# A change to a kernel

A Trainium2 kernel in raw Bass. Each change is traced through the code before it is run; then its result is given, and at the end why.

## The inputs

From the reference program:

~~~python
kernel_name = 'mk_vit_tower_d4_tok_img768_r4_b3973d'
~~~

The reference program's inputs, by name, type and shape:

~~~text
x: float32 [16, 3, 96, 96]
L0_tok_W: float32 [192, 768]
L0_tok_b: float32 [192]
L0_tok_pos: float32 [1, 36, 192]
L0_attn_W_attn: float32 [192, 576]
L0_attn_b_attn: float32 [576]
L0_attn_W_proj: float32 [192, 192]
L0_attn_b_proj: float32 [192]
L0_ffn_router_w: float32 [192, 8]
L0_ffn_router_b: float32 [8]
L0_ffn_w1: float32 [8, 192, 512]
L0_ffn_w2: float32 [8, 192, 512]
L0_ffn_w3: float32 [8, 512, 192]
L1_attn_qkv_w: float32 [576, 192]
L1_attn_proj_w: float32 [192, 192]
L1_attn_proj_b: float32 [192]
L1_ffn_qkv_w: float32 [192, 2304]
L1_ffn_qkv_b: float32 [2304]
L1_ffn_q_norm_w: float32 [64]
L1_ffn_q_norm_b: float32 [64]
L1_ffn_k_norm_w: float32 [64]
L1_ffn_k_norm_b: float32 [64]
L1_ffn_wg_w: float32 [192, 10]
L1_ffn_wg0_w: float32 [192, 2]
L1_ffn_wg1_w: float32 [192, 2]
L1_ffn_proj_w: float32 [768, 192]
L1_ffn_proj_b: float32 [192]
L2_attn_gamma: float32 [192]
L2_attn_beta: float32 [192]
L2_attn_w_qkv: float32 [192, 2304]
L2_attn_w_out: float32 [768, 192]
L2_attn_b_out: float32 [192]
L2_ffn_w_router: float32 [8, 192]
L2_ffn_expert_bias: float32 [8]
L2_ffn_Wg: float32 [8, 384, 192]
L2_ffn_Wu: float32 [8, 384, 192]
L2_ffn_Wd: float32 [8, 192, 384]
L2_ffn_sg: float32 [384, 192]
L2_ffn_su: float32 [384, 192]
L2_ffn_sd: float32 [192, 384]
L3_attn_Wq: float32 [192, 192]
L3_attn_bq: float32 [192]
L3_attn_Wk: float32 [192, 192]
L3_attn_bk: float32 [192]
L3_attn_Wv: float32 [192, 192]
L3_attn_bv: float32 [192]
L3_attn_Wo: float32 [192, 192]
L3_attn_bo: float32 [192]
L3_ffn_router_w: float32 [16, 192]
L3_ffn_w1: float32 [192, 3072]
L3_ffn_w2: float32 [3072, 192]
~~~

## The kernel

This version passes the check below. Parts that the changes do not touch are left out, as marked.

~~~python
from contextlib import ExitStack
import numpy as np
import concourse.bass as bass
from concourse import mybir
ALU = mybir.AluOpType
ACT = mybir.ActivationFunctionType
F32 = mybir.dt.float32
F32R = mybir.dt.float32r
BF16 = mybir.dt.bfloat16
X = mybir.AxisListType.X
B, N, C = 16, 36, 192
NC_ = 2
# ... lines 13 to 27 left out
        self.name, self.hg, self.dim, self.slot, self.stride = name, heads_of_group, dim, slot, stride
        self.ng = 12 // heads_of_group
        self.fq = heads_of_group * dim
        self.fv = heads_of_group * slot
        self.rows = heads_of_group * stride
        self.tm, self.rope, self.qk_norm = token_major, rope, qk_norm
        self.mask, self.gated, self.double_ln = mask, gated, double_ln
        self.v0 = self.ng * 2 * self.fq
        self.width = self.v0 + self.ng * self.fv
        self.vparts = self.ng * self.fv // 384
        self.vpieces = 4 * self.vparts
        self.units = 2 * self.ng
        self.paired = dim == 16
        self.lag = 2 if qk_norm else 1 if token_major else 0
        self.txs = 3 if qk_norm else 2
        self.first_out = max(self.ng + self.lag + 4, self.units + 1 if token_major else 0)
    def unit(self, u):
        return u % self.ng, u // self.ng
class Moe:
    def __init__(self, name, slots, chunks, up, act, experts, topk, owner, lag):
        self.name, self.slots, self.chunks, self.up, self.act = name, slots, chunks, up, act
        self.experts, self.topk, self.owner, self.lag = experts, topk, owner, lag
        self.gated = {"l0f": 7, "l2f": 11, "l3f": 17}[name]
        self.rings = 1 if name == "l0f" else 2
        self.bank = 0 if up else 2
        self.per = chunks * 2
        self.units = slots * self.per
        self.width = chunks * 128 * (2 if up else 1)
    def unit(self, u):
        return u // self.per, u // self.chunks % 2, u % self.chunks
    def expert(self, u):
        s, _, ch = self.unit(u)
        return self.owner[s * self.chunks + ch]
    def weighted(self, u):
        return self.expert(u) < self.experts
    def at(self, i):
        n = i - (self.units - 2 * self.per)
        if n < 0:
            return i
        half, slot, ch = n // (2 * self.chunks), n // self.chunks % 2, n % self.chunks
        return self.units - 2 * self.per + slot * self.per + half * self.chunks + ch
    def place(self, u):
        return next(i for i in range(self.units) if self.at(i) == u)
    def half_end(self, j):
        return self.units - (1 - j) * 2 * self.chunks
    def run(self, i):
        return sum(self.starts_run(v) for v in range(i + 1)) - 1
    def starts_run(self, i):
        u, before = self.at(i), self.at(i - 1) if i else 0
        return i == 0 or (self.expert(u), self.unit(u)[1]) != (self.expert(before), self.unit(before)[1])
A0 = Attn("l0a", 3, 16, 32, N, True, rope=True, mask="causal")
A1 = Attn("l1f", 2, 64, 64, N, True, qk_norm=True, gated=True)
A2 = Attn("l2a", 2, 64, 64, N, False, double_ln=True)
A3 = Attn("l3a", 3, 16, 32, N, False, mask="band")
ATTNS = [A0, A1, A2, A3]
M0 = Moe("l0f", 8, 4, True, ACT.Silu, 8, 1, [s for s in range(8) for _ in range(4)], 12)
M2 = Moe("l2f", 9, 3, True, ACT.Silu, 8, 2, [e for e in [8, *range(8)] for _ in range(3)], 17)
M3 = Moe("l3f", 6, 4, False, ACT.Gelu_apprx_tanh, 16, 8,
         list(range(8)) + [8 + e for e in range(8) for _ in range(2)], 22)
MOES = [M2, M3]
A0.then, A1.then, A2.then, A3.then = None, None, M2, M3
UNIT0 = {a.name: sum(x.units for x in ATTNS[:i]) for i, a in enumerate(ATTNS)}
TM0 = {A0.name: 0, A1.name: A0.units}
V0 = {a.name: sum(2 * x.vpieces for x in ATTNS[:i]) for i, a in enumerate(ATTNS)}
MU0 = {m.name: sum(x.units for x in MOES[:i]) for i, m in enumerate(MOES)}
MS0 = {m.name: sum(x.slots for x in MOES[:i]) for i, m in enumerate(MOES)}
SG0 = {M2.name: 0}
AM0 = {m.name: sum(x.weighted(u) for x in MOES[:i] for u in range(x.units)) for i, m in enumerate(MOES)}
SLOTS = [(m, s) for m in MOES for s in range(m.slots)]
RING = 2
E0, T0, S0, RING0 = 8, 12, 128, 4
# ... lines 99 to 104 stand in the diff
PARTS = 9
WG_ = 1024
GRP = 14
STAGES = [("attn", A0), ("sorted", None), ("grid", None), ("attn", A1), ("attn", A2), ("moe", M2), ("attn", A3), ("moe", M3)]
XT1_N = [2 * sum(1 for k, a in STAGES[:i] if a is not A2) for i in range(len(STAGES))]
XT0_N = [2 * sum(1 for k, a in STAGES[:i] if k != "attn" or a.tm) for i in range(len(STAGES))]
PADDED = [A0, A1, A3]
ROUTER = {"l0f": (0, 8), "l2f": (2, 8), "l3f": (3, 16)}
LN0 = [2 * i + 2 * sum(1 for k, a in STAGES[:i] if k == "attn" and a.double_ln) for i in range(len(STAGES))]
TAKEN = [2 * sum(1 for k, _ in STAGES[:i] if k == "attn") for i in range(len(STAGES) + 1)]
YN = [sum(1 for k, _ in STAGES[:i] if k not in ("moe", "sorted")) for i in range(len(STAGES) + 1)]
XV_N = {"l0a": 0, "l1f": 1, "l2a": 2, "l3a": 3}
CONSTS = ["ident", "posb", "bias0", "mh", "rope", "masks", "bias", "gb", "qn", "ebias", "wr0", "wr1", "wr2", "wr3", "sel"]
def pieces(a, i):
    n = 4 if a.tm else 3
    i -= 1 if a is A2 else 0
    return range(a.vpieces * (i - 1) // n, a.vpieces * i // n) if 1 <= i <= n else ()
def value_bank(a, j, p):
    return (2 if a is A2 and j else 4 + 2 * j) + p % 2
W2 = [(0, 1536, 2304), (1, 1536, 2304), (1, 0, 768), (0, 0, 768), (0, 768, 1536), (1, 768, 1536)]
def w2_needed(col):
    return next(2 * (i // 2 + 1) for i, (_, lo, hi) in enumerate(W2) if lo <= col < hi)
def second_half(stage, a):
    return {A0: 3, A1: 4, A2: None, A3: 3}[a]
def slot_index(m, s):
    return MS0[m.name] + s
def slot_before(m, s):
    n = slot_index(m, s)
    return max((i for i in range(n) if SLOTS[i][1] % RING == s % RING), default=None)
def slot_uses(m, s):
    return sum(SLOTS[i][1] % RING == s % RING for i in range(slot_index(m, s) + 1))
def units_through(n):
    return sum(SLOTS[i][0].per for i in range(n + 1))
def downs_through(n):
    m, s = SLOTS[n]
    return MU0[m.name] + max(m.place(u) for u in range(s * m.per, (s + 1) * m.per)) + 1
def mixed(m, i):
    return AM0[m.name] + sum(m.weighted(m.at(v)) for v in range(i + 1))
def bass_vit_tower(nc, t, out):
    with ExitStack() as ctx:
        def sb(name, shape, dt=F32):
            return ctx.enter_context(nc.sbuf_tensor(name, shape, dt))
        def over(name, shape, dt=F32R):
            with ExitStack() as place:
                return place.enter_context(nc.sbuf_tensor(name, shape, dt))
        def sem(name):
            return ctx.enter_context(nc.semaphore(name))
        PS = ctx.enter_context(nc.psum_tensor("PS", [128, 8, 512], F32))
        PSF = PS[:, :, :].rearrange("p b n -> p (b n)")
        OB = PS[:, 6:8, 0:HN // 2]
        def FB(j, part):
            return PS[:, 4 + 2 * j + part, 0:HN]
        def Y(g):
            return PS[0:TP, (2, 2, 3, 0, 0, 1)[g], (g % TAU % 2) * C:(g % TAU % 2 + 1) * C]
        H = sb("H", [TP, NG, C])
        XN = sb("XN", [TP, NG, 256])
        XT = sb("XT", [128, NC_, B * N])
        W2H = over("W2H", [128, NC_, A2.width])
        ACC = sb("ACC", [128, NG, C])
        BIG = sb("BIG", [128, TOKF * B * N])
        OT = sb("OT", [128, 6 * B * N])
        WTOK = OT[:, 0:TOKF * C].rearrange("p (k f) -> p k f", k=TOKF)
        X2H = over("X2H", [128, NC_, B * VW])
        MIX = sb("MIX", [128, NC_ * B * VW])
        XV = MIX[:, :].rearrange("k (c n) -> k c n", c=NC_)
        st = sb("st", [TP, NG, 6])
        mv = sb("mv", [TP, NG, 2])
        var = sb("var", [TP, NG])
        rstd = sb("rstd", [TP, NG])
        oidx = sb("oidx", [128, T0 - E0], mybir.dt.int32)
        cst = sb("cst", [128, 128])
# ... lines 176 to 236 left out
        XS = OT[:, 0:2 * S0 * T0].rearrange("p (c n) -> p c n", c=2)
# ... lines 238 to 246 left out
        POS = scratch0(176, NG * RANKS, TP).rearrange("p (n g) -> p n g", n=RANKS)
# ... lines 248 to 281 left out
        PTT = over("PTT", [128, T0, B * N])
# ... lines 283 to 288 left out
        XNS = over("XNS", [TP, NG, 384])
        YS = over("YS", [128, T0, 2 * C])
        AH = [sb(f"AH{r}", [128, HN], F32R) for r in range(PARTS)]
        AL = [sb(f"AL{r}", [128, HN], F32R) for r in range(PARTS)]
        S = {n: sem(n) for n in (
# ... lines 294 to 307 left out
            "m0_const", "m0_xhi", "m0_xlo", "m0_mask", "m0_rank", "m0_picked", "m0_gathered", "m0_xs", "m0_diag", "m0_post",
            "m0_post_sb", "m0_back", "m0_index", "m0_up", "m0_sg", "m0_h", "m0_turned", "m0_ht", "m0_down", "m0_yhi", "m0_ylo",
# ... lines 310 to 313 left out
        m0_over = [sem(f"m0_over{r}") for r in range(T0 - E0)]
# ... lines 315 to 439 left out
        def _(pe):
# ... lines 441 to 532 left out
                    mm(FB(j, 0), W[:, 0:128], hi, start=first, stop=False)
                    mm(FB(j, 0), W[:, 256:384], hi, start=False, stop=False)
                    mm(FB(j, 1), both, hi, start=first, stop=False)
                    mm(FB(j, 0), W[:, 0:128], lo, start=False, stop=final)
                    mm(FB(j, 1), both, lo, start=False, stop=final).then_inc(S["w3_done"], 1)
                def by_tokens(j):
                    f1, f2 = summed(m, j, 0), summed(m, j, 1)
                    pe.wait_ge(S["f_sb"], 2 * mi + j + 1)
                    pe.wait_ge(S["f2_sb"], 2 * mi + j + 1)
                    for tau in range(TAU):
                        bank, o = 4 + 2 * j + tau // 2, tau % 2 * C
                        rows = slice(tau * TP, (tau + 1) * TP)
                        tr(PS[0:TP, bank, o:o + 128], f1[:, rows], cst[:, :])
                        last = mm(PS[0:TP, bank, o + 128:o + C], f2[:, rows], sel[:, 24:], start=True, stop=True)
                    last.then_inc(S["ysum_ready"], 1)
                for u in range(m.units + m.lag):
                    if u < m.units:
                        hidden(u)
                    if u == 0:
                        router(*ROUTER[m.name], stage, 0)
                    if u == 1:
                        if m is M3:
                            keep_clock(11, 7, WH[0][:, 0, :])
                        turn(stage, 1)
                    if u == 3:
                        router(*ROUTER[m.name], stage, 1)
                    if u == m.gated:
                        turn_weights()
                    if m.up and 1 <= u - m.gated < 9:
                        spread_both(u - m.gated - 1)
                    if not m.up and 0 <= u - m.lag + 4 < m.units and m.starts_run(u - m.lag + 4):
                        spread_run(u - m.lag + 4)
                    if u >= m.lag:
                        down(u - m.lag)
                    if u - m.lag == m.half_end(0) + 2:
                        by_tokens(0)
                if stage + 1 < len(STAGES):
                    keep_clock(14, 0, WH[0][:, 0, :])
                    turn(stage + 1, 0)
                by_tokens(1)
            def sorted_experts(stage):
                def gather(n):
                    for g in range(NG):
                        pe.wait_ge(S["m0_picked"], NG * n + g + 1)
                        for part, c in ((0, 0), (1, 0), (2, 1)):
                            last = mm(PS[:, GATHER[n] + c, 0:HID0], XNS[:, g, 128 * part:128 * (part + 1)], PM[:, n % 2, g, :],
                                      start=(g == 0 and part != 1), stop=(g == NG - 1 and part != 0), skip_group_check=True)
                    last.then_inc(S["m0_gathered"], 1)
                def ranks():
                    pe.wait_ge(S["m0_mask"], 1)
                    pe.wait_ge(S["m0_const"], 16)
                    mask = rl[0:TP, 3, 0:NG * E0].rearrange("p (g e) -> p g e", g=NG)
                    mm(PS[:, 5, 0:NG * E0], const0("above", 128, TP), rl[0:TP, 3, 0:NG * E0], start=True, stop=False,
                       skip_group_check=True)
                    for g in range(NG - 1):
                        mm(PS[:, 5, (g + 1) * E0:NG * E0].rearrange("p (n e) -> p n e", e=E0), const0("ones", 128, TP),
                           mask[:, g:g + 1, :].to_broadcast([TP, NG - 1 - g, E0]), start=False, stop=(g == NG - 2),
                           skip_group_check=True)
                    for g in range(NG):
                        last = mm(PS[:, 6, 0:E0], const0("ones", 128, TP), mask[:, g, :], start=(g == 0), stop=(g == NG - 1))
                    last.then_inc(S["m0_rank"], 1)
                def positions():
                    pe.wait_ge(S["m0_diag"], 1)
                    pe.wait_ge(S["m0_xs"], 4)
                    for g in range(NG):
                        last = mm(PS[:, 6 + g // TAU, g % TAU * TP:(g % TAU + 1) * TP], const0("ones", 128, TP), DIAG[:, g, :],
                                  start=True, stop=True)
                    last.then_inc(S["m0_post"], 1)
                def up(i):
                    if i < E0:
                        pe.wait_ge(m0_in[i % RING0], 32 * (i // RING0 + 1))
# ... lines 604 to 610 stand in the diff
                    w = GU[i % RING0].rearrange("p (c f) -> p c f", c=2)
                    for k in range(2):
                        for c in range(2):
                            last = mm(PS[:, up_bank(i) + k, 0:HID0], XS[:, c, i * S0:(i + 1) * S0], w[:, c, k * HID0:(k + 1) * HID0],
                                      start=(c == 0), stop=(c == 1))
                    last.then_inc(S["m0_up"], 1)
# ... lines 617 to 623 stand in the diff
                        last = tr(PS[:, 4 + i % 2, k * 128:(k + 1) * 128], HB0[i % 2][:, k * 128:(k + 1) * 128], cst[:, :])
                    last.then_inc(S["m0_turned"], 1)
                def down(i):
                    pe.wait_ge(S["m0_ht"], i + 1)
                    if i < 2:
                        pe.wait_ge(S["m0_post_sb"], 1)
                    else:
                        pe.wait_ge(S["m0_ylo"], i - 1)
                    for k in range(HID0 // 128):
                        last = mm(PS[:, 6 + i % 2, 0:C], HT0[i % 2][:, k * 128:(k + 1) * 128], WD[i % RING0][:, k * C:(k + 1) * C],
                                  start=(k == 0), stop=(k == HID0 // 128 - 1))
                    last.then_inc(S["m0_down"], 1)
                def back(j):
                    pe.wait_ge(S["m0_ht"], T0)
                    if j:
                        pe.wait_ge(S["m0_ylo"], T0)
                    for i in range(T0):
                        pe.wait_ge(S["m0_ylo"], i + 1)
                        pe.wait_ge(S["m0_back"], i + 1)
                        for tau in range(TAU):
                            g = TAU * j + tau
                            for part in range(2):
                                last = mm(PS[0:TP, 4 + 2 * j + tau // 2, tau % 2 * C:(tau % 2 + 1) * C],
                                          PTT[:, i, g * TP:(g + 1) * TP], YS[:, i, part * C:(part + 1) * C],
                                          start=(i == 0 and part == 0 and tau != 1), stop=(i == T0 - 1 and part == 1),
                                          skip_group_check=True)
                    last.then_inc(S["m0_sum"], 1)
                turn(stage, 1)
                for j in range(2):
                    router(*ROUTER["l0f"], stage, j)
# ... lines 654 to 662 stand in the diff
                        positions()
                    if 0 <= i - 1 < T0:
                        turn_hidden(i - 1)
                    if 0 <= i - 2 < T0:
                        down(i - 2)
                for j in range(2):
                    back(j)
                turn(stage + 1, 0)
            def attention(a, stage):
                u0 = UNIT0[a.name]
                W, P2 = wqkv[a.name], wp[a.name]
                def gate_logits(pairs):
                    if 4 in pairs:
                        wait_xv(a, 1)
                    for i in pairs:
                        for c in range(NC_):
                            last = mm(PS[:, 0, i * GRP:(i + 1) * GRP], XV[0:CB[c], c, 2 * i * VW:2 * (i + 1) * VW],
                                      wr[1][0:CB[c], c, :], start=(c == 0), stop=(c == NC_ - 1))
                    return last
                def token_major(u):
                    g, j = a.unit(u)
                    if u >= 1:
                        if a.qk_norm:
                            pe.wait_ge(S["tm_taken"], u)
                        else:
                            pe.wait_ge(S["tm_done"], TM0[a.name] + u)
                    if g == 0:
                        wait_xt(stage, j)
                    for tau in range(TAU):
                        for c in range(NC_):
                            last = mm(PSF[0:TP, 1024 + tau * 2 * a.fq:1024 + (tau + 1) * 2 * a.fq],
                                      tile(XT[0:CB[c], c, 0:B * N], j, tau),
                                      W[0:CB[c], c, g * 2 * a.fq:(g + 1) * 2 * a.fq],
                                      start=(c == 0), stop=(c == NC_ - 1))
                    last.then_inc(S["tm_ready"], 1)
                def split_products(o, pairs):
                    for n, (w, x) in enumerate(pairs):
                        last = mm(o, w, x, start=(n == 0), stop=(n == len(pairs) - 1))
                    return last
                def qk(u):
                    g, j = a.unit(u)
                    U = u0 + u
                    if a.tm:
                        pe.wait_ge(S["tm_done"], TM0[a.name] + u + 1)
                    if a.gated and u == 0:
                        pe.wait_ge(S["r_shift"], 2)
                    if u >= 1:
                        pe.wait_ge(S["q_sb"], U)
                        pe.wait_ge(S["k_sb"], U)
                    for k in range(2):
                        if a.paired and a.tm:
                            for tau in range(TAU):
                                for r in range(2):
                                    o = (2 * tau + k) * VW
                                    last = mm(PS[VW * r:VW * (r + 1), k, tau * TP // 2:(tau + 1) * TP // 2].rearrange("f (i m) -> f i m", m=NB),
                                              TX[u % a.txs][:, o:o + VW],
                                              cst[0:TP, 0:TP].rearrange("p (i r m) -> p r i m", r=2, m=NB)[:, r],
                                              start=True, stop=True)
                        elif a.paired:
                            wide = VW if k == 0 else a.fq
                            for r in range(2):
                                for c in range(NC_):
                                    off = (2 * g + k) * a.fq
                                    last = mm(PS[VW * r:VW * r + wide, k, 0:HN // 2].rearrange("f (b n) -> f b n", n=N),
                                              W[0:CB[c], c, off:off + wide], xv_half(c, j, CB[c])[:, r:HB:2, :],
                                              start=(c == 0), stop=(c == NC_ - 1))
                        elif a is A2:
                            o = (2 * g + k) * a.fq
                            if u == 0 and k == 0:
                                pe.wait_ge(S["y_taken"], TAKEN[stage])
                            pe.wait_ge(S["w2_lo"], w2_needed(o))
                            last = split_products(PS[:, k, 0:HN].rearrange("f (b n) -> f b n", b=HB), [
# ... lines 735 to 916 left out
                mm(PS[:, 7, 0:HN], WTOK[:, n, 0:128], BIG[:, 0:HN], start=True, stop=True)
            pe.wait_ge(S["in_first"], 16 * FIRST)
            turn(0, 0)
            for i, (kind, arg) in enumerate(STAGES):
                if kind == "moe":
                    moe(arg, i)
                elif kind == "sorted":
                    sorted_experts(i)
                elif kind == "attn":
                    attention(arg, i)
                else:
                    grid_attention(i)
        @block.scalar
        def _(act):
            activation = nc.scalar.activation
            def x2_high(k, j):
                for c in range(NC_):
                    act.wait_ge(S["x2_made"], 2 * j + c + 1)
                    activation(x2(2 * c, j), x2_full(c, j), ACT.Copy).then_inc(S["x2_hi"], 1)
            def w2_split(n):
                if n == 0:
                    act.wait_ge(in_w2[0], 48)
                if n == 2:
                    act.wait_ge(in_w2[1], 48)
                if n == 3:
                    act.wait_ge(S["tm_sum"], A1.units)
                if n == 4:
                    act.wait_ge(in_w2[2], 48)
                c, lo, hi = W2[n]
                activation(w2_high(c, lo, hi), wqkv["l2a"][:, c, lo:hi], ACT.Copy).then_inc(S["w2_hi"], 1)
            def evac_xt(k, kind, a, j):
                def copy(o, i):
                    return activation(o, i, ACT.Copy)
                act.wait_ge(S["ln_turned"], 2 * k + j + 1)
                if kind != "attn" or a.tm:
                    xt_copy(copy, 0, j, kind == "grid").then_inc(S["xt0_ready"], 1)
                if kind == "attn":
                    copy(xv_half(0, j, 128).rearrange("k b (m t) -> k t b m", t=TAU),
                         PS[:, 4 + 2 * j, 0:HN].rearrange("k (t b m) -> k t b m", t=TAU, b=HB)).then_inc(S["xv0_ready"], 1)
            def evac_split(k, m, j):
                def copy(o, i):
                    return activation(o, i, ACT.Copy)
                mi, cols = MOES.index(m), slice(HN * j, HN * (j + 1))
                act.wait_ge(S["ln_turned"], 2 * k + j + 1)
                if j == 0:
                    copy(XT[:, 0, cols], turned(j, 0, 0, 128)).then_inc(S["xt0_ready"], 1)
                copy(XT[0:64, 1, cols], turned(j, 1, 0, 64)).then_inc(S["xt1_ready"], 1)
                if j == 1:
                    act.wait_ge(S["xt0_ready"], XT0_N[k] + 2)
                copy(XH[:, cols], turned(j, 0, 0, 128)).then_inc(S["x_high"], 1)
                copy(X1[:, cols], turned(j, 1, 0, 128)).then_inc(S["x1_high"], 1)
            def sorted_experts(k):
                def half(j):
                    gs = slice(TAU * j, TAU * (j + 1))
                    act.wait_ge(S["ln_normed"], 2 * k + j + 1)
                    activation(XNS[:, gs, 0:128], XN[:, gs, 0:128], ACT.Copy).then_inc(S["m0_xhi"], 1)
                    activation(XNS[:, gs, 256:320], XN[:, gs, 128:C], ACT.Copy).then_inc(S["m0_xhi"], 1)
                    act.wait_ge(S["ln_turned"], 2 * k + j + 1)
                    activation(XT[:, 0, HN * j:HN * (j + 1)], turned(j, 0, 0, 128), ACT.Copy).then_inc(S["xt0_ready"], 1)
                def silu(i):
                    act.wait_ge(S["m0_up"], i + 1)
                    if i >= 2:
                        act.wait_ge(S["m0_h"], i - 1)
                    activation(SG0B[i % 2], PS[:, up_bank(i), 0:HID0], ACT.Silu).then_inc(S["m0_sg"], 1)
                def hidden_turned(i):
                    act.wait_ge(S["m0_turned"], i + 1)
                    if i >= 2:
                        act.wait_ge(S["m0_down"], i - 1)
                    activation(HT0[i % 2], PS[:, 4 + i % 2, 0:HID0], ACT.Copy).then_inc(S["m0_ht"], 1)
                def high(i):
                    act.wait_ge(S["m0_down"], i + 1)
# ... lines 988 to 998 stand in the diff
                        act.wait_ge(S["m0_post"], 1)
                        activation(POST.rearrange("p (j n) -> p j n", j=2), PS[:, 6:8, 0:HN], ACT.Copy).then_inc(S["m0_post_sb"], 1)
                    if 0 <= i - 1 < T0:
                        hidden_turned(i - 1)
                    if 0 <= i - 2 < T0:
                        high(i - 2)
                    if i == T0 - 1:
                        router_exp(0, NG * E0, TP)
            def up_high(m, s, part):
                r, before = s % RING, slot_before(m, s)
                if part == 0:
                    act.wait_ge(gu_in[r], 48 * slot_uses(m, s))
                    if before is not None:
                        act.wait_ge(S["g_ready"], units_through(before))
                activation(WH[r][:, part, 0:m.width], RG[r][:, part, 0:m.width], ACT.Copy).then_inc(S["gu_hi"], 1)
            def down_high(m, s):
                r, before = s % RING, slot_before(m, s)
                act.wait_ge(dn_in[r], 16 * slot_uses(m, s))
                if before is not None:
                    act.wait_ge(S["w3_done"], downs_through(before))
                activation(DW[r][:, 0:m.chunks, 0:C], RD[r][:, 0:m.chunks * C].rearrange("p (k f) -> p k f", f=C),
                           ACT.Copy).then_inc(S["dn_hi"], 1)
            def moe(m, k):
                u0, mi = MU0[m.name], MOES.index(m)
                def gate(u):
                    U = u0 + u
                    act.wait_ge(S["g_ready"], U + 1)
                    if m.up:
                        if SG0[m.name] + u >= 2:
                            act.wait_ge(S["a_ready"], U - 1)
                        activation(SG[u % 2][:, :], PS[:, u % 2, 0:HN], m.act).then_inc(S["sg_ready"], 1)
                    else:
                        if u >= 12 * m.rings:
                            act.wait_ge(S["ah_lo"], u0 + m.place(u - 12 * m.rings) + 1)
                        activation(af(m, u), PS[:, m.bank + u % 2, 0:HN], m.act).then_inc(S["a_ready"], 1)
                def high(i):
                    u, I = m.at(i), u0 + i
                    if m.weighted(u):
                        act.wait_ge(S["am_ready"], mixed(m, i))
                    else:
                        act.wait_ge(S["a_ready"], u0 + u + 1)
                    if I >= PARTS:
                        act.wait_ge(S["w3_done"], I - PARTS + 1)
                    activation(AH[I % PARTS][:, :], af(m, u), ACT.Copy).then_inc(S["ah_hi"], 1)
                def weights_turned():
                    act.wait_ge(S["ct_ready"], mi + 1)
                    e2 = 2 * m.experts
                    activation(CT[0:e2, :].rearrange("p (j n) -> p j n", j=2), PS[0:e2, 4:7:2, 0:HN],
                               ACT.Copy).then_inc(S["ct_sb"], 1)
                def spread(e):
                    act.wait_ge(S["cb_ready"], 16 * mi + 2 * e + 1)
                    activation(weight(m, e, 0), PS[:, 6, 0:HN], ACT.Copy).then_inc(cb_sb[0], 1)
                evac_split(k, m, 0)
                for u in range(m.units + m.lag):
                    if u < m.units:
                        gate(u)
                    if u == 1:
                        evac_split(k, m, 1)
                    if u == 3:
                        router_tanh(ROUTER[m.name][0], NG * m.experts)
                    if u == 4:
                        router_squares(ROUTER[m.name][0], NG * m.experts)
                    s, v = u // m.per, u % m.per
                    if s + 1 < m.slots and v in (0, 2):
                        up_high(m, s + 1, v // 2)
                    if u == m.gated:
                        weights_turned()
                    if m.up and 1 <= u - m.gated < 9:
                        spread(u - m.gated - 1)
                    if 0 <= u - m.lag + 2 < m.units:
                        high(u - m.lag + 2)
                    s, v = (u - m.lag) // m.per + 1, (u - m.lag) % m.per
# ... lines 1071 to 1259 left out
        def _(dve):
# ... lines 1261 to 1549 left out
            def sorted_experts(k):
# ... lines 1551 to 1553 left out
                    V.tensor_tensor(XNS[:, gs, 128:256], XN[:, gs, 0:128], XNS[:, gs, 0:128].bitcast(F32), ALU.subtract)
                    V.tensor_tensor(XNS[:, gs, 320:384], XN[:, gs, 128:C], XNS[:, gs, 256:320].bitcast(F32),
                                    ALU.subtract).then_inc(S["m0_xlo"], 1)
                def positions(mask):
                    dve.wait_ge(S["m0_rank"], 1)
                    dve.wait_ge(S["m0_const"], 16)
                    rank, total = PS[0:TP, 5, 0:NG * E0].rearrange("p (g e) -> p g e", g=NG), PS[:, 6, 0:E0]
                    cube = lambda x, n: x.rearrange("p (a b) -> p a b", a=n)
                    more = cube(scratch0(0, 4 * E0), E0)
                    link(V.tensor_tensor(more, total.unsqueeze(2).to_broadcast([128, E0, 4]), cube(const0("thr", 4 * E0), E0), ALU.is_gt))
                    link(V.tensor_reduce(scratch0(32, E0), more, X, ALU.add))
                    square = cube(scratch0(48, E0 * E0), E0)
                    link(V.tensor_tensor(square, tri[:, 0:E0, 0:E0], scratch0(32, E0).unsqueeze(1).to_broadcast([128, E0, E0]), ALU.mult))
                    link(V.tensor_reduce(scratch0(112, E0), square, X, ALU.add))
                    link(V.scalar_tensor_tensor(scratch0(120, E0), scratch0(112, E0), float(S0), const0("over", E0), ALU.mult, ALU.add))
                    wide = [TP, NG, E0]
                    place, other = cube(scratch0(128, NG * E0, TP), NG), cube(scratch0(208, NG * E0, TP), NG)
                    V.tensor_tensor(place, rank, const0("base", E0, TP).unsqueeze(1).to_broadcast(wide), ALU.add)
                    link(V.tensor_scalar(other, rank, float(S0), None, ALU.is_ge))
                    link(V.tensor_tensor(other, other, scratch0(120, E0, TP).unsqueeze(1).to_broadcast(wide), ALU.mult))
                    link(V.tensor_tensor(place, place, other, ALU.add))
                    link(V.tensor_tensor(place, place, mask, ALU.mult))
                    link(V.tensor_reduce(POS[:, 0, :], place, X, ALU.add))
                def picked(n):
                    if n >= 2:
                        dve.wait_ge(S["m0_gathered"], n - 1)
                    for g in range(NG):
                        V.tensor_scalar(PM[:, n % 2, g, :], const0("iota", HID0, TP), POS[:, n, g:g + 1], None,
                                        ALU.is_equal).then_inc(S["m0_picked"], 1)
                    if n + 1 < RANKS:
                        link(V.tensor_scalar(POS[:, n + 1, :], POS[:, 0, :], -float(HID0 * (n + 1)), None, ALU.add))
                def diagonals():
                    for g in range(NG):
                        last = V.tensor_scalar(DIAG[:, g, :], cst[0:TP, 0:TP], POS[:, 0, g:g + 1], None, ALU.mult)
                    last.then_inc(S["m0_diag"], 1)
                def owners():
                    n = T0 - E0
                    cube = lambda x: x.rearrange("p (a b) -> p a b", a=n)
                    first, end, lo, hi = scratch0(112, E0), scratch0(32, E0), cube(scratch0(256, n * E0)), cube(scratch0(288, n * E0))
                    kth = cube(const0("kth", n * E0))
                    link(V.tensor_tensor(end, end, first, ALU.add))
                    V.tensor_tensor(lo, first.unsqueeze(1).to_broadcast([128, n, E0]), kth, ALU.is_le)
                    link(V.tensor_tensor(hi, end.unsqueeze(1).to_broadcast([128, n, E0]), kth, ALU.is_le))
                    link(V.tensor_tensor(lo, lo, hi, ALU.subtract))
                    link(V.tensor_tensor(lo, lo, cube(const0("eth", n * E0)), ALU.mult))
                    link(V.tensor_reduce(scratch0(320, n), lo, X, ALU.add))
                    V.tensor_scalar(oidx[:, :], scratch0(320, n), float(S0), const0("part", 1), ALU.mult, ALU.add).then_inc(S["m0_index"], 1)
                def back(i):
                    V.tensor_scalar(PTT[:, i, :], POST, const0("slot", T0)[:, i:i + 1], None, ALU.is_equal).then_inc(S["m0_back"], 1)
                def hidden(i):
                    dve.wait_ge(S["m0_sg"], i + 1)
                    if i >= 2:
                        dve.wait_ge(S["m0_turned"], i - 1)
                    V.tensor_tensor(HB0[i % 2], SG0B[i % 2], PS[:, up_bank(i) + 1, 0:HID0], ALU.mult).then_inc(S["m0_h"], 1)
                def low_out(i):
                    dve.wait_ge(S["m0_yhi"], i + 1)
                    V.tensor_tensor(YS[:, i, C:2 * C], PS[:, 6 + i % 2, 0:C], YS[:, i, 0:C].bitcast(F32),
                                    ALU.subtract).then_inc(S["m0_ylo"], 1)
                low(0)
                half_turned(k, 1)
                view = router_shift(M0)
                chosen = router_probs(M0, view)
                router_largest(M0, chosen)
                router_mask(M0, view, chosen)
                low(1)
                positions(view(3, 0, E0))
                for n in range(RANKS):
                    picked(n)
                diagonals()
                owners()
                for i in range(T0 + 2):
                    if i < T0:
# ... lines 1626 to 1636 stand in the diff
                kind, a = STAGES[k - 1] if k else ("patch", None)
                y = YN[k] - 1
                if kind == "patch":
                    dve.wait_ge(S["patch_summed"], j + 1)
                    g = TAU * j
                    V.tensor_tensor(H[:, g:g + 2, :].rearrange("p g f -> p (g f)"), PS[0:TP, 2 - 2 * j, 0:2 * C],
                                    posb[:, 0:2, :].rearrange("p g f -> p (g f)"), ALU.add)
                    link(V.tensor_tensor(H[:, g + 2, :], Y(g + 2), posb[:, 2, :], ALU.add))
                elif kind in ("moe", "sorted"):
                    if kind == "moe":
                        dve.wait_ge(S["ysum_ready"], 2 * MOES.index(a) + j + 1)
                    else:
                        dve.wait_ge(S["m0_sum"], j + 1)
                    g, pair, third = TAU * j, PS[0:TP, 4 + 2 * j, 0:2 * C], PS[0:TP, 5 + 2 * j, 0:C]
                    if kind == "sorted":
                        V.tensor_copy(ACCB[:, g:g + 2, :], pair.rearrange("p (g f) -> p g f", g=2))
                        link(V.tensor_copy(ACCB[:, g + 2, :], third))
                        for g in range(TAU * j, TAU * (j + 1)):
                            last = V.scalar_tensor_tensor(H[:, g, :], ACCB[:, g, :], maxp[:, g:g + 1], H[:, g, :],
                                                          ALU.mult, ALU.add)
                        link(last)
                    else:
                        flat = H[:, g:g + 2, :].rearrange("p g f -> p (g f)")
                        V.tensor_tensor(flat, pair, flat, ALU.add)
                        last = V.tensor_tensor(H[:, g + 2, :], third, H[:, g + 2, :], ALU.add)
                        if a is M3:
                            last.then_inc(S["h_out"], 1)
                        else:
                            link(last)
                else:
                    dve.wait_ge(S["y_ready"], 2 * y + j + 1)
                    dve.wait_ge(S["bias_added"], y + 1)
                    g = TAU * j
                    flat = H[:, g:g + 2, :].rearrange("p g f -> p (g f)")
                    V.tensor_tensor(flat, PS[0:TP, 2 - 2 * j, 0:2 * C], flat, ALU.add)
                    last = V.tensor_tensor(H[:, g + 2, :], Y(g + 2), H[:, g + 2, :], ALU.add)
                    if kind == "attn":
                        last.then_inc(S["y_taken"], 1)
                        dve.wait_ge(S["y_taken"], TAKEN[k - 1] + j + 1)
                    else:
                        link(last)
            GATES = [(0, 10), (10, 2), (12, 2)]
            def gate(o, n, k):
                return rl[0:128, k, 0:HB * GRP].rearrange("p (g e) -> p g e", g=HB)[:, :, o:o + n]
            def gate_shift():
                dve.wait_ge(S["logits"], 2)
                logits = PS[:, 0, 0:HB * GRP].rearrange("p (g e) -> p g e", g=HB)
                last, _ = softmax(128, (HB, GRP), GATES, logits)
                last.then_inc(S["r_shift"], 1)
            def gate_choice():
                normalise(128, (HB, GRP), GATES, lambda k, o, n: gate(o, n, k), 1)
                p, m10 = gate(0, 10, 2), gate(0, 10, 3)
                top_mask(m10, p, 128, HB, 10, 2)
                link(V.tensor_tensor(m10, m10, p, ALU.mult))
            def gate_weights():
                m10, tot = gate(0, 10, 3), rs[:, 0, 0:HB]
                link(V.tensor_reduce(tot, m10, X, ALU.add))
                link(V.tensor_scalar(tot, tot, FEPS, None, ALU.max))
                link(V.reciprocal(tot, tot))
                w0 = gate(10, 2, 2)
                link(V.tensor_scalar(w0, w0, 4.0, None, ALU.mult))
                link(V.tensor_tensor(tot, tot, w0[:, :, 1], ALU.mult))
                link(V.tensor_tensor(m10, m10, tot.unsqueeze(2).to_broadcast([128, HB, 10]), ALU.mult))
                sh = gate(12, 2, 2)
                link(V.tensor_tensor(sh, sh, w0[:, :, 0:1].to_broadcast([128, HB, 2]), ALU.mult))
                for hh in range(2):
                    V.tensor_copy(GP[:, hh, 0, :], sh[:, :, hh])
                    last = V.tensor_copy(GP[:, hh, 1:6, :].rearrange("p g b -> p b g"), m10[:, :, hh:10:2])
                last.then_inc(S["gates_made"], 1)
            def attention(a, stage):
                u0 = UNIT0[a.name]
                def normalised_heads(u):
# ... lines 1709 to 1840 left out
        def _(pool):
# ... lines 1842 to 1861 left out
            for i, (kind, arg) in enumerate(STAGES):
# ... lines 1863 to 1875 left out
                if kind == "sorted":
                    for n_ in range(T0 - E0):
# ... lines 1878 to 1904 left out
def layouts(a):
# ... lines 1906 to 1965 left out
    put("slot", np.arange(128)[:, None] + S0 * np.arange(T0))
# ... lines 1967 to 2024 left out
~~~

## The check

Each version is built for the chip and then run in the instruction-level simulator with its race detector on. The run must end, and the outputs must be finite and agree with the reference within bounds. A version can fail by a data race, a semaphore race, a deadlock, NaN or inf, wrong values, a read of memory that it has not written, or a refusal by the build. The simulator fills memory that was never written with NaN and refuses most reads of bytes that still belong to an earlier tile.

## Change 1, to the kernel above

~~~diff
--- before.py
+++ after.py
@@ -99,6 +99,7 @@
 HID0 = 512
 RANKS = S0 * T0 // HID0
 GATHER = [4, 6, 0]
+LATE = 3
 BLOB = dict(zip(("iota", "above", "ones", "thr", "kth", "eth", "base", "over", "slot", "part"),
                 np.cumsum([0, HID0, 128, 128, 32, 32, 32, E0, E0, T0]).tolist()))
 BLOB_W = BLOB["part"] + 1
@@ -604,7 +605,7 @@
                     else:
                         pe.wait_ge(m0_over[i - E0], 32)
                     pe.wait_ge(S["m0_xs"], 2 * (i * S0 // HID0 + 1))
-                    if i == 1:
+                    if i == LATE:
                         pe.wait_ge(S["m0_xs"], 2 * RANKS)
                     if i >= 2:
                         pe.wait_ge(S["m0_h"], i - 1)
@@ -617,7 +618,7 @@
                 def turn_hidden(i):
                     pe.wait_ge(S["m0_h"], i + 1)
                     if i < 2:
-                        pe.wait_ge(S["m0_xs"], 2 * RANKS)
+                        pe.wait_ge(S["m0_xs"], 2 * RANKS - 2)
                     else:
                         pe.wait_ge(S["m0_ht"], i - 1)
                     for k in range(HID0 // 128):
@@ -654,9 +655,12 @@
                 ranks()
                 pe.wait_ge(S["m0_xlo"], 2)
                 pe.wait_ge(S["y_taken"], TAKEN[stage])
-                for n in range(RANKS):
+                for n in range(RANKS - 1):
                     gather(n)
                 for i in range(T0 + 2):
+                    if i == LATE:
+                        pe.wait_ge(S["m0_h"], LATE - 1)
+                        gather(RANKS - 1)
                     if i < T0:
                         up(i)
                     if i == 0:
@@ -988,11 +992,15 @@
                     activation(YS[:, i, 0:C], PS[:, 6 + i % 2, 0:C], ACT.Copy).then_inc(S["m0_yhi"], 1)
                 for j in range(2):
                     half(j)
-                for n in range(RANKS):
+                def sorted_rows(n):
                     act.wait_ge(S["m0_gathered"], n + 1)
                     for c in range(2):
                         activation(XS[:, c, n * HID0:(n + 1) * HID0], PS[:, GATHER[n] + c, 0:HID0], ACT.Copy).then_inc(S["m0_xs"], 1)
+                for n in range(RANKS - 1):
+                    sorted_rows(n)
                 for i in range(T0 + 2):
+                    if i == LATE:
+                        sorted_rows(RANKS - 1)
                     if i < T0:
                         silu(i)
                     if i == 0:
@@ -1626,11 +1634,13 @@
                         hidden(i)
                     if 0 <= i - 2 < T0:
                         low_out(i - 2)
-                    if i == 0:
+                    if i == LATE + 1:
                         dve.wait_ge(S["m0_post_sb"], 1)
                         dve.wait_ge(S["m0_gathered"], RANKS)
+                    if i > LATE:
+                        for n in range(2 * (i - LATE) - 2, min(2 * (i - LATE), T0)):
+                            back(n)
                     if i < T0:
-                        back(i)
                         centre(i)
                 largest(M0, view)
             def stream(k, j):
~~~

### Trace

1. The diff in order.
 - New constant `LATE = 3`.
 - `up`: the wait `m0_xs >= 2 * RANKS` moves from i == 1 to i == 3.
 - `turn_hidden`: for i < 2 the wait drops from `2 * RANKS` to `2 * RANKS - 2` on `m0_xs` (banks 4 and 5).
 - PE main part: only gathers 0 and 1 run before the loop. `gather(2)` (banks 0 and 1, reads XNS and PM) runs at i == 3 after `m0_h >= 2`.
 - ACT: `sorted_rows(2)` (reads banks 0 and 1, writes XS columns 1024 to 1535) moves to i == 3, before `silu(3)`.
 - DVE: the waits on `m0_post_sb` and `m0_gathered` move from i == 0 to i == 4, and `back(n)` runs two per trip from there.

2. Constants. T0 = 12, S0 = 128 and HID0 = 512, so RANKS = 1536 // 512 = 3, and GATHER = [4, 6, 0]. B * N = 576. XNS has NG groups of TP tokens; the body of `up_bank` is left out.

3. Does any `up` read XS columns that are not yet written? `pe.wait_ge(S["m0_xs"], 2 * (i * S0 // HID0 + 1))` gives 2 for i = 0..3, 4 for i = 4..7 and 6 for i = 8..11. Trips 0 to 2 read columns 0 to 383, all from rank 0. From i = 3 on, the PE has waited for 6. Closed by that wait line.

4. Do banks 0 and 1 collide? If odd units use them, `up(1)` fills them, `silu(1)` reads the first and `hidden(1)` reads both after `m0_sg >= 2`. `pe.wait_ge(S["m0_h"], LATE - 1)` waits for 2, so both readers are done before `gather(2)` starts. `up(3)` then waits for `m0_xs >= 6`, which follows both evacuations. If even units used them, `up(2)` would be live at that point, but the old wait at i == 1 fits the odd assignment. The printed waits agree with the odd mapping; the mapping itself is left out.

5. Does the lowered `turn_hidden` wait expose bank 4 or 5? Gather 0 fills banks 4 and 5, and its two copies bring `m0_xs` to 2. The wait for 4 covers them. `down(0)` and `down(1)` use banks 6 and 7, which `positions` filled; they wait on `m0_post_sb >= 1`, and `positions` itself waits for `m0_xs >= 4`. Closed.

6. Does the new order form a cycle?
 - PE at i = 3 needs `m0_h >= 2`, which DVE posts at its i = 1 after `silu(1)`; ACT reaches that before its own i = 3.
 - ACT at i = 3 needs `m0_gathered >= 3`, which PE posts before `up(3)`.
 - `gather(2)` needs `m0_picked` from `picked(2)`, which waits for `m0_gathered >= 1`; that comes from gather 0.
 - DVE at i = 4 needs gather 2 and `m0_post_sb`, both issued earlier.
 - `back` on DVE runs n = 0,1 at i = 4, then 2,3, and 10,11 at i = 9. At i = 10 the range is 12 to 12, which is empty. `m0_back` reaches 12 and the PE loop in `back(j)` can end.
 No cycle appears.

7. Who else writes the operands of `gather(2)` before it runs? It reads `XNS[:, g, 128 * part:128 * (part + 1)]` for every g. The declarations are:
 - `XNS = over("XNS", [TP, NG, 384])`
 - `YS = over("YS", [128, T0, 2 * C])`
 - `AH = [sb(f"AH{r}", ...)]`
 `over` enters the tensor in its own ExitStack and returns from inside it, so the place is released at once. The language's context manager deallocates on exit. YS, declared on the next line, therefore starts at the address of XNS, and the AH buffers lie over both. 2 * C = 384, so group g of XNS and row i = g of YS are the same 384 words on partitions 0 to TP - 1.

8. When is YS first written? ACT `high(0)` does `activation(YS[:, i, 0:C], PS[:, 6 + i % 2, 0:C], ACT.Copy)` after `m0_down >= 1`. In the ACT loop `if 0 <= i - 2 < T0: high(i - 2)` puts `high(0)` in trip 2. `sorted_rows(2)`, which holds the wait for `m0_gathered >= 3`, comes only in trip 3. In the old order all three `sorted_rows` stood ahead of the loop on ACT, so every gather had completed before `high(0)`.

9. Is there another wait between `high(0)` and `gather(2)`? On PE, trip 2 issues `up(2)`, `turn_hidden(1)` and `down(0)`; `down(0)` posts `m0_down`. Trip 3 then waits only for `m0_h >= 2`, and inside `gather(2)` for `m0_picked >= 13` up to `>= NG * 2 + NG`. None of these counts the ACT copy `high(0)`. From the other side, `high(0)` waits for `m0_down >= 1`, posted by a matmul issued before `gather(2)`, and that says nothing about gather 2 having read XNS. So the write of words 0 to 191 of group 0 is ordered neither before nor after the read by `gather(2)`.

10. Does DVE add to it? `low_out(0)` runs in DVE trip 2, after `m0_yhi >= 1`, and writes `YS[:, 0, C:2 * C]`, words 192 to 383 of group 0. Its `m0_gathered` wait now stands in trip 4, so it too is unordered with the gather. `low_out(1)` in trip 3 writes group 1 with no such wait either. `high(1)` follows `sorted_rows(2)` on ACT and is guarded.

11. Could the overlap be harmless because the token values are dead? Group 0 of XNS holds the high and low token parts for the third rank, which the experts i = 8..11 read through XS. If the copy wins, those rows hold expert outputs, not the token values. The race exists on any schedule, since no semaphore path joins the two accesses.

12. Remaining places. `hidden` and `silu` now write HB0 and SG0B before gather 2; their placement relative to PM is left out. `diagonals` precedes the loop as it did. Postponing `back` keeps its PTT writes behind `m0_gathered >= RANKS`.

13. Forecast. The certain fault is the YS write by `high(0)` and `low_out(0)` over XNS, unordered with the late `gather(2)`. Here the race detector should meet the unordered accesses first. A data race in SBUF is expected.

Verdict before the run: it fails with a data race (chance of passing: 4 in 100).

### Result

The version read memory that it had not written, or went out of bounds.

~~~text
RuntimeError: Attempt to read data for sbuf tensor XNS (id: 91) accessed memory that's potentially conflicting with
  - YS (line 150, 
~~~

## Trying a fix

Steps 7 to 9 found it: the cut message names XNS, read by `gather(2)`, and YS, which `high(0)` and `low_out(0)` write. A repair must put the `m0_gathered >= 3` wait before `high(0)`; on ACT that also orders `low_out(0)`, through `m0_yhi`.

~~~diff
--- before.py
+++ after.py
@@ -1000,6 +1000,4 @@
                     sorted_rows(n)
                 for i in range(T0 + 2):
-                    if i == LATE:
-                        sorted_rows(RANKS - 1)
                     if i < T0:
                         silu(i)
@@ -1009,4 +1007,6 @@
                     if 0 <= i - 1 < T0:
                         hidden_turned(i - 1)
+                    if i == LATE - 1:
+                        sorted_rows(RANKS - 1)
                     if 0 <= i - 2 < T0:
                         high(i - 2)
~~~

ACT now waits for gather 2 in trip 2, before its first YS write. No cycle follows: `gather(2)` needs `m0_h >= 2` and `m0_picked`, neither of which depends on `high(0)`. `up(3)` still waits for both copies. The remaining risk is left-out placement: SG0B, HB0, HT0 or the output of `centre` may lie over XNS or PM, and the postponed `back` reads POST later than before. Chance of passing: 71 in 100.

The patched version passed the check.

The run confirms the order; it was simulated, not run on a chip. The patch cures the fault and keeps `LATE = 3`. It gives up `high(0)` and `low_out(0)` running ahead of the last gather. "A repair must put" the wait before `high(0)` is too strong: issuing `gather(2)` before `down(0)` on the PE, or giving YS bytes of its own, would also part the accesses. The placement risks named in the forecast are guesses at left-out lines.

## Why change 1 failed

A tensor made by `over` gives its space back on return, so a later tensor may lie on its bytes; each write of the later tensor to the shared bytes has to follow the last read that needs the earlier tensor's values there, or be ordered before those values are written. Before the change ACT passed `m0_gathered >= 3` ahead of its whole loop, and that protected every `high` and, through `m0_yhi`, every `low_out`.

A chip would be exposed too (not run): the Trainium skill's architecture page says engines run in parallel and are ordered only by semaphores, so `gather(2)` could read expert outputs.

The trace in hindsight. Steps 7 to 9 reached the cause; step 13 chose the wrong report: "the race detector should meet the unordered accesses first". It assumed an order between two checks. The stated check also refuses a read of bytes that belong to another tile, and step 7 had just shown that XNS and YS are two tensors on the same bytes. The PE issues the matmul that releases `high(0)` before `gather(2)`, so a read after the write was the case to weigh.

Step 11 considered the copy winning but spoke only of values. It also misnamed group 0 of XNS, which is one group of tokens that all three gathers read, not the parts for the third rank.

Step 10 is false on `low_out(1)`. It waits for `m0_yhi >= 2`, posted by `high(1)`, which follows `sorted_rows(2)` on ACT; it is ordered after the gather. Only `low_out(0)` lacked that order among the DVE writes to YS, and in the patched version it has it.

Step 4 is wrong that `hidden(1)` reads both banks. It reads `SG0B[1]` and the bank `up_bank(1) + 1`; `silu(1)` reads the first bank. The wait for `m0_h >= 2` still covers both readers.

To carry over. When a read is moved later in a kernel whose tensors are released and re-placed, find, on each engine, the writes to the tensor laid over the same bytes, and the wait or chain of waits that orders them after the read. If the write can come first, this simulator may report the read as a conflict between tensors and not as a race.
